# A change to a kernel

A Trainium2 kernel in raw Bass. Each change is traced through the code before it is run; then its result is given, and at the end why.

## The inputs

From the reference program:

~~~python
kernel_name = 'mk_xattn_ffn_d4_seqx_r8_194e41'
~~~

The reference program's inputs, by name, type and shape:

~~~text
x: float32 [64, 128, 128]
ctx_1024: float32 [64, 120, 128]
fside_BxSxS2_0: float32 [64, 128, 120]
mask_Bx1xSxS2_ik1: int32 [64, 1, 128, 120]
mask_BxSxS2_bk1: bool [64, 128, 120]
L0_xattn_Wq: float32 [128, 128]
L0_xattn_bq: float32 [128]
L0_xattn_Wk: float32 [128, 128]
L0_xattn_bk: float32 [128]
L0_xattn_Wv: float32 [128, 128]
L0_xattn_bv: float32 [128]
L0_xattn_Wo: float32 [128, 128]
L0_xattn_bo: float32 [128]
L0_xattn_distance_scaling: float32 []
L0_ffn_weight: float32 [128, 128]
L1_xattn_W_q: float32 [128, 128]
L1_xattn_b_q: float32 [128]
L1_xattn_W_k: float32 [128, 128]
L1_xattn_b_k: float32 [128]
L1_xattn_W_v: float32 [128, 128]
L1_xattn_b_v: float32 [128]
L1_xattn_W_o: float32 [128, 128]
L1_xattn_b_o: float32 [128]
L1_ffn_w1: float32 [512, 128]
L1_ffn_conv_w: float32 [512, 1, 3]
L1_ffn_conv_b: float32 [512]
L1_ffn_w2: float32 [128, 512]
L2_xattn_Wq: float32 [128, 128]
L2_xattn_Wk: float32 [128, 128]
L2_xattn_Wv: float32 [128, 128]
L2_xattn_Wo: float32 [128, 128]
L2_xattn_bo: float32 [128]
L2_ffn_W1: float32 [8, 128, 512]
L2_ffn_b1: float32 [8, 512]
L2_ffn_W2: float32 [8, 512, 128]
L2_ffn_b2: float32 [8, 128]
L3_xattn_Wq: float32 [128, 128]
L3_xattn_bq: float32 [128]
L3_xattn_Wk: float32 [128, 128]
L3_xattn_bk: float32 [128]
L3_xattn_Wv: float32 [128, 128]
L3_xattn_bv: float32 [128]
L3_ffn_ln1_weight: float32 [128]
L3_ffn_ln1_bias: float32 [128]
L3_ffn_ln2_weight: float32 [128]
L3_ffn_ln2_bias: float32 [128]
L3_ffn_qkv_weight: float32 [256, 128]
L3_ffn_proj_weight: float32 [128, 128]
L3_ffn_router_weight: float32 [128, 8]
L3_ffn_moe_w1: float32 [8, 128, 512]
L3_ffn_moe_w2: float32 [8, 512, 128]
~~~

## The kernel

This version passes the check below. Parts that the changes do not touch are left out, as marked.

~~~python
from contextlib import ExitStack
import numpy as np
import concourse.bass as bass
from concourse import mybir
F32 = mybir.dt.float32
BF16 = mybir.dt.bfloat16
F16 = mybir.dt.float16
I32 = mybir.dt.int32
U8 = mybir.dt.uint8
ALU = mybir.AluOpType
ACT = mybir.ActivationFunctionType
AX = mybir.AxisListType
P = 128
NB = 64
NC = 120
NH = 16
DH = P // NH
HG = 4
NG = NH // HG
NE = 8
# ... lines 21 to 24 left out
QSCALE = [float(1.0 / np.sqrt(np.float32(w))) for w in (DH, DH, DH, P, DH)]
MASKED = -(2.0 ** 100)
ROUND = 1.5 * 2.0 ** 23
# ... lines 28 to 31 left out
def build(nc, d, out):
    with ExitStack() as ctx:
        def sb(name, shape, dt=F32):
            return ctx.enter_context(nc.sbuf_tensor(name, shape, dt))
        x = sb("x", [P, NB, P])
        h_all = sb("h_all", [P, NB, P])
# ... lines 38 to 41 left out
        ident, hada, onesf = cpack[:, 0:P], cpack[:, P:2 * P], cpack[:, 2 * P:3 * P]
        groupmask, inmask = cpack[:, 3 * P:3 * P + NG], cpack[:, 3 * P + NG:3 * P + NG + HG]
        descend = cpack[:, 3 * P + NG + HG:3 * P + NG + HG + NE]
        behind = cpack[:, 3 * P + NG + HG + NE:]
        identb = sb("identb", [P, P], BF16)
# ... lines 47 to 57 stand in the diff
        nmr = sb("nmr", [P, NB])
        t1 = sb("t1", [P, NB])
# ... lines 60 to 66 left out
        biasb = sb("biasb", [P, 2, NC], BF16)
        bias2 = sb("bias2", [P, 2, NC], BF16)
# ... lines 69 to 92 stand in the diff
                                      .rearrange("p (b a n) -> p b a n", b=2, a=4) for k in range(4))
        nrm = ex[:, 0, 0:4 * P].rearrange("p (a n) -> p a n", a=4)
        logs = xT_all[:, :, 0:NC]
        wconv = h_all[:, 0:12, :].rearrange("p a n -> p (a n)").rearrange("p (k n) -> p k n", k=3)
        convb = h_all[0:3, 12:14, :].rearrange("p a n -> p (a n)").bitcast(BF16)
# ... lines 98 to 105 left out
        hid = ex[:, :, :].rearrange("p a (c n) -> p a c n", c=FC)
        ra, rb, rc_, rd = (work[:, k, :].rearrange("p (s e) -> p s e", e=NE) for k in range(4))
        selbf = workb[:, 0, :]
        ps = ctx.enter_context(nc.psum_tensor("ps", [P, 8, 512], F32))
        a_ps = [ps[:, 0, :], ps[:, 1, :]]
# ... lines 111 to 124 stand in the diff
        ATT = [0, 1, 2, 3, 4]
        USES = {n: ATT for n in names}
        USES.update({n: [0, 1, 2, 3] for n in ("xn_ready", "xbo_ready", "ctx_in0", "ctx_in1")})
# ... lines 128 to 134 stand in the diff
        USES.update({n: [10, 11] for n in ("f_mm", "f_q", "f_qT", "f_qTs", "f_out", "f_nrm", "f_o")})
        USES.update({n: [11] for n in ("f_act", "f_scale")})
        def nth(name, s, i, k=1, n=1):
            return (USES[name].index(s) * NB + i) * n + k
        def nth_dma(name, s, t):
            return 16 * (USES[name].index(s) * (NB // 2) + t + 1)
        def bc(ap, n):
            return ap.unsqueeze(1).to_broadcast([ap.shape[0], n, ap.shape[1]])
        def bl(ap, n):
            return ap.unsqueeze(2).to_broadcast([ap.shape[0], ap.shape[1], n])
        def high(ap):
            return ap.bitcast(BF16).rearrange("p (n two) -> p n two", two=2)[:, :, 1]
        def item(I, k):
            t, j = I
            return t + (j + k) // 2, (j + k) % 2
        def num(I):
            return 2 * I[0] + I[1]
        def at(tensor, i):
            if isinstance(i, int):
                return tensor[:, i, :]
            return tensor[:, bass.ds(i, 1), :].rearrange("p a n -> p (a n)")
# ... lines 156 to 172 left out
        block = ctx.enter_context(nc.Block())
        N_CONSTS, N_WEIGHTS = 6, 9
        @block.sync
# ... lines 176 to 182 stand in the diff
            for c in range(2):
                part = slice(c * NB // 2, (c + 1) * NB // 2)
                sp.dma_start(x[:, part, :], d["x"][part].rearrange("b s n -> s b n")).then_inc(S[f"x_in{c}"], 16)
# ... lines 186 to 191 left out
            sp.dma_start(ex[0:3, 1, 0:FF], d["convb"].to_broadcast([3, FF])).then_inc(S["weights_in"], 16)
            sp.dma_start(b1c[:], d["b1c"]).then_inc(S["weights_in"], 16)
            sp.dma_start(b2c[:], d["b2c"]).then_inc(S["weights_in"], 16)
            for c in range(4):
                part = slice(c * NB // 4, (c + 1) * NB // 4)
# ... lines 197 to 256 left out
            sp.dma_start(rows[:], d["rows"][5].unsqueeze(0).to_broadcast([P, 2, P])).then_inc(S["stage_w_in"], 16)
            for c in range(4):
                sp.wait_ge(S["u_made"], NB // 16 * (c + 1))
                part = slice(c * NB // 4, (c + 1) * NB // 4)
                sp.dma_start(u_dram[part].rearrange("s b n -> b s n"), xT_all[:, part, :]).then_inc(S["u_out"], 16)
# ... lines 262 to 264 left out
            sp.dma_start(rows[:], d["rows"][6].unsqueeze(0).to_broadcast([P, 2, P])).then_inc(S["stage_w_in"], 16)
            for c in range(4):
                part = slice(c * NB // 4, (c + 1) * NB // 4)
                sp.dma_start(xT_all[:, part, :], y_dram[part].rearrange("s b n -> b s n")).then_inc(S[f"y_in{c}"], 16)
# ... lines 269 to 272 left out
        def _(pe):
            pe.wait_ge(S["setup_dve"], 1)
            pe.transpose(ps[:, 0, 0:64].bitcast(BF16), workb[:, 0, 0:P], identb[:]).then_inc(S["setup_pe"], 1)
            pe.matmul(ps[:, 1, 0:P], onesf, work[:, 3, 0:P], start=True, stop=True)
            pe.matmul(ps[:, 2, 0:2], onesf, sm[:, 0:2], start=True, stop=True).then_inc(S["setup_pe"], 1)
# ... lines 278 to 290 stand in the diff
                    else:
                        pe.wait_ge(S[f"u_in{j}"], 2 * nth_dma("u_in0", s, t))
                    mm = pe.transpose(front[:, 0:P], xn[:, j, :], ident)
                    if s < 4:
                        mm = pe.transpose(front[:, P:P + NC], ctx_sb[:, j, :], ident[0:NC, 0:NC])
                    mm.then_inc(S["T_ready"], 1)
                def kv_src(j):
                    return xcT[:, j, 0:P] if s == 4 else xcT[:, j, P:P + NC]
                def project(I):
                    t, j = I
                    pe.wait_ge(S["xcT_ready"], nth("xcT_ready", s, num(I)))
                    pe.matmul(front[:, 0:P], wm[:, 0, :], xcT[:, j, 0:P], start=True, stop=True)
                    pe.matmul(front[:, P:P + nk], wm[:, 1, :], kv_src(j), start=True, stop=True
# ... lines 304 to 428 stand in the diff
            def wait4(name, s, t, j, back_by=0):
                pe.wait_ge(S[name], nth(name, s, 4 * t + j - back_by))
            def hadamard_ffn():
                def four(name, I, k=3):
                    pe.wait_ge(S[name], nth(name, 10, 4 * num(I) + k))
                def turn(I, used):
                    if used:
                        four("f_xT", item(I, -1))
                    for k in range(4):
                        four("f_nrm", I, k)
                        pe.transpose(ps[:, 0, k * P:(k + 1) * P], nrm4[:, I[1], k, :], ident).then_inc(S["f_T"], 1)
# ... lines 440 to 446 left out
                def turn_rounded(I, used):
                    if used:
                        four("f_qTs", item(I, -1))
                    for k in range(4):
                        four("f_q", I, k)
                        pe.transpose(ps[:, 3, k * 64:(k + 1) * 64].bitcast(BF16),
                                     workb[:, k, I[1] * P:(I[1] + 1) * P], identb[:]).then_inc(S["f_qT"], 1)
# ... lines 454 to 472 left out
            def conv_ffn():
                def turn(I, used):
                    for k in range(2):
                        pair("f_xn", I, k)
                        if used and not k:
                            pair("f_xT", item(I, -1))
                        pe.transpose(ps[:, 6, k * P:(k + 1) * P], xn[:, 2 * I[1] + k, :], ident
                                     ).then_inc(S["f_T"], 1)
# ... lines 481 to 521 left out
                def turn(t, bank):
                    for j in range(4):
                        wait4("f_xn", 12, t, j)
                        if bank is None:
                            wait4("f_xT", 12, t, j, 4)
                        elif not j:
                            wait4("f_xT", 12, t, 3, 4)
                        o = ps[:, j, 0:P] if bank is None else ps[:, bank, j * P:(j + 1) * P]
                        pe.transpose(o, xn[:, j, :], ident).then_inc(S["f_T"], 1)
# ... lines 531 to 571 left out
            def moe():
# ... lines 573 to 586 left out
                def down(t, e):
# ... lines 588 to 590 left out
                    for r in range(4):
                        for c in range(FC):
                            mm = pe.matmul(ps[:, 4 + e % 2, r * P:(r + 1) * P], hid[:, e % 2, c, r * P:(r + 1) * P],
# ... lines 594 to 606 left out
            def turn_all_moe():
                with pe.Fori(0, NB // 4) as t:
                    for j in range(4):
                        wait4("f_xn", 13, t, j)
                        wait4("f_xT", 13, t, j, 4)
                        pe.transpose(ps[:, j, 0:P], xn[:, j, :], ident).then_inc(S["f_T"], 1)
# ... lines 613 to 626 left out
        def _(act):
# ... lines 628 to 630 left out
            def attention(s):
                nk = nkeys(s)
                def copy_turned(I):
                    t, j = I
                    act.wait_ge(S["T_ready"], nth("T_ready", s, num(I)))
                    w = P if s == 4 else P + NC
                    act.copy(xcT[:, j, 0:w], front[:, 0:w]).then_inc(S["xcT_ready"], 1)
# ... lines 638 to 662 stand in the diff
                        return
                    if wait:
                        act.wait_ge(S["T_ready"], nth("T_ready", s, num(I) - 2))
                    act.activation(xn[:, j, :], at(x, num(I)), ACT.Identity, bias=col(nmr, num(I)),
                                   scale=col(rstd, num(I))).then_inc(S["xn_ready"], 1)
# ... lines 668 to 685 stand in the diff
                copy_turned((0, 0))
# ... lines 687 to 693 stand in the diff
                    for j in range(4):
                        act.wait_ge(S["f_T"], nth("f_T", s, 4 * t + j))
                        act.copy(dst(t, j), ps[:, j, 0:P]).then_inc(S["f_xT"], 1)
                return f
            def hadamard_ffn():
                def four(name, I, k=3):
                    act.wait_ge(S[name], nth(name, 10, 4 * num(I) + k))
                def body(I, has):
                    if has(3):
# ... lines 703 to 705 left out
                        for k in range(4):
                            i = 4 * num(new) + k
                            act.activation(nrm4[:, new[1], k, :], at(x, i), ACT.Identity, bias=col(nmr, i),
                                           scale=col(rstd, i)).then_inc(S["f_nrm"], 1)
                    if has(2):
                        far = item(I, 2)
# ... lines 712 to 714 left out
                        for k in range(4):
                            act.copy(nT4[:, far[1], k, :], ps[:, 0, k * P:(k + 1) * P]).then_inc(S["f_xT"], 1)
# ... lines 717 to 725 left out
            def conv_ffn():
                def pair(name, I, k=1):
                    act.wait_ge(S[name], nth(name, 11, 2 * num(I) + k))
                def norm(I, used):
                    for k in range(2):
# ... lines 731 to 733 left out
                        act.activation(nrm[:, 2 * I[1] + k, :], at(x, i), ACT.Identity, bias=col(nmr, i),
                                       scale=col(rstd, i)).then_inc(S["f_nrm"], 1)
# ... lines 736 to 844 left out
        def _(dve):
            chain = [0]
            def link(ins):
                chain[0] += 1
                ins.then_inc(S["dve_step"], 1)
                dve.wait_ge(S["dve_step"], chain[0])
            class Loop:
# ... lines 852 to 854 left out
                def turn(self, t):
                    self.t, self.k = t, 0
# ... lines 857 to 864 left out
            def finish_stats(n):
# ... lines 866 to 871 left out
                dve.tensor_tensor(t2[:], me, mo, ALU.add).then_inc(S["sq_in"], 1)
# ... lines 873 to 875 left out
                ins = dve.scalar_tensor_tensor(nmr[:], t2[:], -0.5, rstd[:], ALU.mult, ALU.mult)
                link_go(ins)
            def link_go(ins):
                go[0] += 1
                ins.then_inc(S["stage_go"], 1)
# ... lines 881 to 886 left out
            def all_stats(src, first, last):
# ... lines 888 to 890 left out
                chain[0] += last - first
                dve.wait_ge(S["dve_step"], chain[0])
            dve.memset(sm[:, 11:12], 1e-9).then_inc(S["tiny_ready"], 1)
            dve.wait_ge(S["consts_in"], 16 * N_CONSTS)
            link(dve.tensor_copy(identb[:], cpack[:, 0:P]))
# ... lines 896 to 909 stand in the diff
                all_stats(x, c * NB // 2, (c + 1) * NB // 2)
            dve.wait_ge(S["weights_in"], 16 * N_WEIGHTS)
            w0, w1, w2 = work[:, 0, 0:P], work[:, 1, :], work[:, 2, :]
            dve.tensor_reduce(sm[:, 0:1], w1, AX.X, ALU.add, apply_absolute_value=True)
# ... lines 914 to 936 left out
            for r in range(2):
                link(dve.scalar_tensor_tensor(bias_left, convb, behind[0:3, r:r + 1], bias_left, ALU.mult, ALU.add))
                link(dve.tensor_copy(convb, bias_left))
            finish_stats(1)
            def attention(s):
# ... lines 942 to 968 stand in the diff
                    for g in groups:
                        dve.wait_ge(S["a_ready"], nth("a_ready", s, i, g + 1, NG))
                        dve.tensor_reduce(negmax[:, j, HG * g:HG * g + HG],
                                          a_ps[g % 2][:, 0:HG * nk].rearrange("p (a n) -> p a n", a=HG),
                                          AX.X, ALU.max, negate=True).then_inc(S["max_ready"], 1)
                def max_parts(I):
# ... lines 975 to 1021 stand in the diff
                    if s < 4:
# ... lines 1023 to 1053 stand in the diff
                if s < 4:
                    chain[0] += NB
                    dve.wait_ge(S["dve_step"], chain[0])
            def quantise(n, src, k0, hi, tmp, dst, mark, hold, out, dequant=False):
# ... lines 1058 to 1069 left out
                for j in range(n):
                    if dequant:
                        ins = dve.tensor_scalar(dst(j), tmp(j), -ROUND, sc[:, k0 + j, 1:2], ALU.add, ALU.mult)
                    else:
                        ins = dve.tensor_scalar(dst(j), tmp(j), -ROUND, None, ALU.add)
                    ins.then_inc(out, 1)
# ... lines 1076 to 1312 left out
        def _(pool):
            def settled():
                pool.sem_inc(S["pool_step"], 1)
            def attention(s):
                nk = nkeys(s)
                def bias(I, used):
                    t, j = I
                    i = num(I)
# ... lines 1321 to 1327 stand in the diff
                        pool.tensor_tensor(biasf[:, j, :], at(logs, i), dscale[:, 0:1].to_broadcast([P, NC]), ALU.mult
                                           ).then_inc(S["biasf_ready"], 1)
                        pool.wait_ge(S["biasf_ready"], nth("biasf_ready", s, i))
                        settled()
# ... lines 1332 to 1337 left out
                        pool.tensor_copy(bias2[:, j, :], biasf[:, j, :]).then_inc(S["bias2_ready"], 1)
# ... lines 1339 to 1342 left out
                    pool.wait_ge(S[f"bias_in{j}"], nth_dma("bias_in0", s, t))
                    raw = braw[:, j, :].bitcast(I32) if s == 1 else braw_u[:, j, :]
# ... lines 1345 to 1368 stand in the diff
                        pool.wait_ge(S["xn_ready"], nth("xn_ready", s, i))
                        pool.tensor_tensor(at(x, i), at(x, i), rows[:, 1, :], ALU.add).then_inc(S["xbo_ready"], 1)
                    if s == 3:
                        pool.wait_ge(S["xn_ready"], nth("xn_ready", s, i))
                def body(I, has):
# ... lines 1374 to 1380 stand in the diff
                bias((0, 0), False)
                steps(pool, body)
            def expert_back():
                for half in range(2):
                    pool.wait_ge(S["f_acc"], NE * (half + 1))
                    with pool.Fori(half * NB // 8, (half + 1) * NB // 8) as t:
                        for j in range(4):
                            pool.wait_ge(S["f_back"], 4 * t + j + 1)
                            settled()
                            pool.tensor_copy(work[:, j, 0:P], at(h_all, 4 * t + j)).then_inc(S["f_cp"], 1)
            def add_hidden():
                with pool.Fori(0, NB // 4) as t:
                    pool.wait_ge(S["y_added"], t + 1)
                    for j in range(4):
                        i = 4 * t + j
                        pool.tensor_tensor(at(x, i), at(x, i), at(h_all, i), ALU.add).then_inc(S["x_added"], 1)
            def keep_turned():
                with pool.Fori(0, NB // 4) as t:
                    for j in range(4):
                        pool.wait_ge(S["f_xT"], nth("f_xT", 13, 4 * t + j))
                        settled()
                        pool.tensor_copy(at(xT_all, 4 * t + j), work[:, j, 0:P]).then_inc(S["f_cp"], 1)
# ... lines 1403 to 1418 left out
def kernel(**inputs):
# ... lines 1420 to 1429 left out
    groupmask = (p[:, None] // (HG * DH) == np.arange(NG)[None]).astype(f)
    inmask = (p[:, None] // DH % HG == np.arange(HG)[None]).astype(f)
    descend = np.broadcast_to(np.arange(NE, 0, -1, dtype=f), (P, NE))
    behind = -(p[:, None] > np.arange(2)[None]).astype(f)
    cpack = np.concatenate([eye, had, np.ones((P, P), f), groupmask, inmask, descend, behind], axis=1)
    causal2 = np.where(p[None] <= p[:, None], 0.0, MASKED).astype(f)
# ... lines 1436 to 1443 stand in the diff
    qkv = a["L3_ffn_qkv_weight"]
    moe_q, moe_k, moe_v = qkv[r + (h % 2) * DH + e], qkv[r + 2 * DH + e], qkv[r + 3 * DH + e]
    z = np.zeros((P, P), f)
    wm = np.stack([np.stack([w.T for w in ws]) for ws in (
# ... lines 1448 to 1453 left out
    cols = np.stack([a["L0_xattn_bq"], a["L0_xattn_bk"], a["L1_xattn_b_q"], a["L1_xattn_b_k"], zr, zr,
                     a["L3_xattn_bq"], a["L3_xattn_bk"], zr, zr], axis=1)
    rows = np.stack([np.stack(v) for v in (
# ... lines 1457 to 1479 left out
~~~

## The check

Each version is built for the chip and then run in the instruction-level simulator with its race detector on. The run must end, and the outputs must be finite and agree with the reference within bounds. A version can fail by a data race, a semaphore race, a deadlock, NaN or inf, wrong values, a read of memory that it has not written, or a refusal by the build. The simulator fills memory that was never written with NaN and refuses most reads of bytes that still belong to an earlier tile. The race detector takes semaphore waits and drains, with what follows from them, as order. Queue order serves between TensorE's matmuls and transposes, except in the row-tile case below; on another engine it does not order a compute instruction's write after an earlier compute instruction's read, whatever the distance. It also counts as data races, when nothing orders them, two engines on one PSUM bank and 32-partition quadrant, reads included; two matmuls from different row tiles of one tiling mode into one bank and quadrant; and two Pool instructions in which different Q7 cores both read or both write the same 16 partitions, the cores being counted from each operand's start partition. A wait on an engine's compute instruction covers its earlier compute instructions. Most reads of SBUF or PSUM bytes last written under another tensor's name are refused, padding included.

## Change 1, to the kernel above

~~~diff
--- before.py
+++ after.py
@@ -47,11 +47,11 @@
         causalb = sb("causalb", [P, 2, P], BF16)
         trib = sb("trib", [P, P], BF16)
         onesb = sb("onesb", [P, P], BF16)
-        selb = sb("selb", [P, NH, P], BF16)
+        selb = sb("selb", [P, HG, P], BF16)
+        onesp = sb("onesp", [P, HG, HG * DH])
         wm = sb("wm", [P, 4, P])
         cols = sb("cols", [P, 10])
-        qscale = sb("qscale", [P, 5, NG])
-        qbias = sb("qbias", [P, 5, NG])
+        qbias = sb("qbias", [P, 5])
         rows = sb("rows", [P, 2, P])
         stats = sb("stats", [P, NB, 6])
         rstd = sb("rstd", [P, NB])
@@ -69,24 +69,20 @@
         bias3 = sb("bias3", [P, 2, NC], BF16)
         xcT = sb("xcT", [P, 2, 2 * P])
         qk = sb("qk", [P, 4, FF])
-        qgrp = qk[:, 0:2, :].rearrange("p a (g n) -> p a g n", g=NG)
+        qs = qk[:, 0:2, 0:P]
         kblk = qk[:, 2:4, :]
-        vf = sb("vf", [P, 2, P])
-        vparts = sb("vparts", [P, 2, NH, 3, DH + 1], BF16)
-        vleft = sb("vleft", [P, P])
-        osum = sb("osum", [P, 2, NH, DH + 1])
+        vpad = sb("vpad", [P, 2, HG, P])
         negmax = sb("negmax", [P, 2, NH])
         mparts = sb("mparts", [P, 2, P], BF16)
         mT = sb("mT", [P, 2, P], BF16)
         ex = sb("ex", [P, 2, NH * P])
-        exl = sb("exl", [P, 2, NH * P], F16)
-        rec = sb("rec", [P, 2, NH])
-        o_sb = sb("o_sb", [P, 2, P])
+        ffb = sb("ffb", [P, 2, NH * P], BF16)
+        rec = sb("rec", [P, 2, P])
         oT = sb("oT", [P, 2, P])
         y_sb = sb("y_sb", [P, 2, P])
         work = qk[:, :, :]
-        workb = exl[:, 0, :].bitcast(BF16).rearrange("p (a n) -> p a n", a=4)
-        qT = exl[:, 1, :].bitcast(BF16).rearrange("p (a n) -> p a n", a=4)
+        workb = ffb[:, 0, :].rearrange("p (a n) -> p a n", a=4)
+        qT = ffb[:, 1, :].rearrange("p (a n) -> p a n", a=4)
         xqT = sb("xqT", [P, 4, P + 2])
         sc = sb("sc", [P, 8, 4])
         nrm4, nT4, round4, scaled4 = (ex[:, k // 2, (k % 2) * 1024:(k % 2 + 1) * 1024]
@@ -111,14 +107,14 @@
         b_ps = [ps[:, 2:4, :].rearrange("p a n -> p (a n)"), ps[:, 4:6, :].rearrange("p a n -> p (a n)")]
         front, back = ps[:, 6, :], ps[:, 7, :]
         mT_ps = ps[:, 0, 0:64].bitcast(BF16)
-        oT_ps = ps[:, 1, 0:P]
+        num_ps, den_ps, v_ps, o_ps = (back[:, k * P:(k + 1) * P] for k in range(4))
         u_dram = nc.dram_tensor("u_dram", [NB, P, P], F32, kind="Internal").ap()
         y_dram = nc.dram_tensor("y_dram", [NB, P, P], F32, kind="Internal").ap()
         names = """consts_in weights_in stage_w_in u_out ctx_in0 ctx_in1 bias_in0 bias_in1 u_in0 u_in1
             y_out0 y_out1 y_in0 y_in1 y_in2 y_in3 moe_w_in out_done stage_go sq_in sq_out dve_step setup_dve setup_pe
-            xn_ready T_ready xcT_ready proj_ready vproj_ready vf_ready v1_ready vleft_ready v2_ready vparts_ready osum_ready el_ready q_ready k_ready bln_ready
+            xn_ready T_ready xcT_ready proj_ready vproj_ready vpad_ready q_ready k_ready bln_ready
             biasf_ready bias_ready bleft_ready bias2_ready bias3_ready a_ready max_ready mparts_ready mT_out mT_ready b_ready e_ready pv_ready rec_ready eps_ready
-            o_ready oT_out oT_ready wo_ready xbo_ready x_done
+            o_ready wo_ready xbo_ready x_done
             f_nrm f_o f_scale q0_step scaled qx_step qh_step f_xn f_T f_xT f_mm f_q f_qT f_qTs f_out f_act f_up f_gelu f_down f_acc f_cp f_back f_backT
             f_lg f_copied h_ready un_ready hn_ready hn_scaled u_made y_added x_added x_in0 x_in1 dist_in0 dist_in1 dist_in2 dist_in3 tiny_ready pool_step route_dve route_pe route_act ffn2_done sp_step""".split()
         S = {n: ctx.enter_context(nc.semaphore(n)) for n in names}
@@ -128,7 +124,7 @@
         USES.update({n: [0, 1, 3] for n in ("bias_ready",)})
         USES.update({n: [1, 3] for n in ("bias_in0", "bias_in1")})
         USES.update({n: [0] for n in ("bln_ready", "biasf_ready", "bleft_ready", "bias2_ready", "bias3_ready")})
-        USES.update({n: [0, 1, 2, 4] for n in ("oT_out", "oT_ready", "wo_ready", "rec_ready")})
+        USES.update({n: [3] for n in ("eps_ready",)})
         USES.update({n: [4] for n in ("u_in0", "u_in1", "y_out0", "y_out1")})
         USES.update({n: [10, 11, 12, 13] for n in ("f_T", "f_xT")})
         USES.update({n: [11, 12, 13] for n in ("f_xn",)})
@@ -176,7 +172,7 @@
         def _(sp):
             sp.dma_start(cpack[:], d["cpack"]).then_inc(S["consts_in"], 16)
             sp.dma_start(h_all[:, 32:36, :], d["bpack"]).then_inc(S["consts_in"], 16)
-            sp.dma_start(h_all[:, 36:36 + NH, :], d["selpack"]).then_inc(S["consts_in"], 16)
+            sp.dma_start(h_all[:, 36:36 + HG, :], d["selpack"]).then_inc(S["consts_in"], 16)
             sp.dma_start(cols[:], d["cols"]).then_inc(S["consts_in"], 16)
             sp.dma_start(dscale[:], d["dscale"].to_broadcast([P, 1])).then_inc(S["consts_in"], 16)
             sp.dma_start(router[:], d["router"]).then_inc(S["consts_in"], 16)
@@ -278,13 +274,12 @@
             def attention(s):
                 nk = nkeys(s)
                 bias = {0: biasb, 1: biasb, 3: biasb}.get(s)
-                def turn(I, first=False, out_read=False):
+                def turn(I, first=False):
                     t, j = I
                     i = num(I)
-                    if out_read and s != 3:
-                        pe.wait_ge(S["x_done"], nth("x_done", s, i - 4))
                     if not first:
-                        pe.wait_ge(S["vf_ready"], nth("vf_ready", s, i - 1))
+                        pe.wait_ge(S["q_ready"], nth("q_ready", s, i - 1))
+                        pe.wait_ge(S["k_ready"], nth("k_ready", s, i - 1))
                     if s < 4:
                         pe.wait_ge(S["xn_ready"], nth("xn_ready", s, i))
                         pe.wait_ge(S[f"ctx_in{j}"], nth_dma("ctx_in0", s, t))
@@ -304,125 +299,115 @@
                               ).then_inc(S["proj_ready"], 1)
                 def project_v(I):
                     t, j = I
-                    pe.wait_ge(S["q_ready"], nth("q_ready", s, num(I)))
-                    pe.wait_ge(S["k_ready"], nth("k_ready", s, num(I)))
-                    pe.matmul(front[0:nk, 2 * P:3 * P], kv_src(j), wm[:, 2, :], start=True, stop=True
+                    pe.matmul(v_ps[0:nk, :], kv_src(j), wm[:, 2, :], start=True, stop=True
                               ).then_inc(S["vproj_ready"], 1)
-                def scores_by_query(I, first, groups):
+                def scores_by_query(I, first, half):
                     t, j = I
                     i = num(I)
-                    if 0 in groups:
+                    if half == 0:
                         pe.wait_ge(S["q_ready"], nth("q_ready", s, i))
                         pe.wait_ge(S["k_ready"], nth("k_ready", s, i))
                         if bias is not None:
                             pe.wait_ge(S["bias_ready"], nth("bias_ready", s, i))
                     b = biasb[:, j, 0:nk] if bias is not None else causalb[:, (0 if s == 2 else 1), 0:nk]
-                    for g in groups:
-                        if not (first and g < 2):
-                            pe.wait_ge(S["max_ready"], nth("max_ready", s, i, g - 1, NG))
-                        pe.matmul(a_ps[g % 2][:, 0:HG * nk], identb[:], bc(b, HG), start=True, stop=False)
-                        pe.matmul(a_ps[g % 2][:, 0:HG * nk], high(qgrp[:, j, g, :]),
-                                  high(kblk[:, j, 0:HG * nk]), start=False, stop=True
-                                  ).then_inc(S["a_ready"], 1)
+                    for c in range(2):
+                        if half or not first:
+                            pe.wait_ge(S["max_ready"], nth("max_ready", s, i, 2 * half + c - 2, NG))
+                        pe.matmul(a_ps[c][:, 0:HG * nk], identb[:], bc(b, HG), start=True, stop=False)
+                    for c in range(2):
+                        g = 2 * half + c
+                        of = slice(g * 32, g * 32 + 32)
+                        pe.matmul(a_ps[c][:, 0:HG * nk], high(qs[of, j, :]), high(kblk[of, j, 0:HG * nk]),
+                                  start=False, stop=True).then_inc(S["a_ready"], 1)
                 def turn_max(I):
                     t, j = I
                     pe.wait_ge(S["mparts_ready"], nth("mparts_ready", s, num(I), 2, 2))
                     pe.transpose(mT_ps, mparts[:, j, :], identb[:]).then_inc(S["mT_out"], 1)
-                def scores_by_key(I, first, k):
+                def bank(g):
+                    return b_ps[g // 2][0:nk, (g % 2) * 512:(g % 2) * 512 + 512]
+                def scores_by_key(I, first):
                     t, j = I
                     i = num(I)
-                    if s == 0 and k == 0:
+                    if s == 0:
                         pe.wait_ge(S["bias3_ready"], nth("bias3_ready", s, i))
-                    if k % 2 == 0 and not first:
-                        pe.wait_ge(S["e_ready"], nth("e_ready", s, i - 1, k // 2 + 1, 2))
-                    o = b_ps[k // 2][0:nk, (k % 2) * 512:(k % 2) * 512 + 512]
                     b = biasb[:, j, 0:nk] if bias is not None else causalb[:, (0 if s == 2 else 1), 0:nk]
-                    pe.matmul(o, b, bc(identb[:], NG), start=True, stop=False, skip_group_check=True)
-                    if s == 0:
-                        for part in (bias2, bias3):
-                            pe.matmul(o, part[:, j, :], bc(identb[:], NG), start=False, stop=False,
-                                      skip_group_check=True)
-                    pe.matmul(o, kblk[:, j, k * nk:(k + 1) * nk], qgrp[:, j, :, :], start=False, stop=False,
-                              skip_group_check=True)
-                def less_max(I, k):
-                    t, j = I
-                    if k == 0:
-                        pe.wait_ge(S["mT_ready"], nth("mT_ready", s, num(I)))
-                    o = b_ps[k // 2][0:nk, (k % 2) * 512:(k % 2) * 512 + 512]
+                    parts = [b, bias2[:, j, :], bias3[:, j, :]] if s == 0 else [b]
                     for g in range(NG):
-                        mm = pe.matmul(o[:, g * P:(g + 1) * P], selb[:, HG * g + k, 0:nk], mT[:, j, :],
-                                       start=False, stop=True, skip_group_check=True)
-                    if k % 2:
-                        mm.then_inc(S["b_ready"], 1)
-                def values(I, first, half):
+                        if g % 2 == 0 and not first:
+                            pe.wait_ge(S["e_ready"], nth("e_ready", s, i - 1, g // 2 + 1, 2))
+                        for n, part in enumerate(parts):
+                            pe.matmul(bank(g), part, bc(identb[:], HG), start=n == 0, stop=False, skip_group_check=True)
+                    for k in range(HG):
+                        for g in range(NG):
+                            of = slice(g * 32, g * 32 + 32)
+                            pe.matmul(bank(g)[:, k * P:(k + 1) * P], kblk[of, j, k * nk:(k + 1) * nk], qs[of, j, :],
+                                      start=False, stop=False, skip_group_check=True)
+                def less_max(I):
+                    t, j = I
+                    pe.wait_ge(S["mT_ready"], nth("mT_ready", s, num(I)))
+                    for k in range(HG):
+                        for g in range(NG):
+                            of = slice(g * 32, g * 32 + 32)
+                            mm = pe.matmul(bank(g)[:, k * P:(k + 1) * P], selb[of, k, 0:nk], mT[of, j, :],
+                                           start=False, stop=True, skip_group_check=True)
+                    mm.then_inc(S["b_ready"], 1)
+                def values(I, first):
                     t, j = I
                     i = num(I)
-                    if half == 0:
-                        pe.wait_ge(S["vparts_ready"], nth("vparts_ready", s, i))
-                        if not first:
-                            pe.wait_ge(S["osum_ready"], nth("osum_ready", s, i - 1))
-                    pe.wait_ge(S["el_ready"], nth("el_ready", s, i, half + 1, 2))
-                    for block in range(8 * half, 8 * half + 8):
-                        h = block % NG * HG + block // NG
-                        o, q = back[:, h * 27:h * 27 + 27], slice(block * P, (block + 1) * P)
-                        v = vparts[0:nk, j, h, :, :].rearrange("p a e -> p (a e)")
-                        pe.matmul(o, high(ex[0:nk, j, q]), v, start=True, stop=False)
-                        mm = pe.matmul(o, exl[0:nk, j, q], v, start=False, stop=True)
-                    if half:
-                        mm.then_inc(S["pv_ready"], 1)
-                def turn_out(I):
+                    pe.wait_ge(S["vpad_ready"], nth("vpad_ready", s, i))
+                    if not first:
+                        pe.wait_ge(S["o_ready"], nth("o_ready", s, i - 1))
+                    pe.wait_ge(S["e_ready"], nth("e_ready", s, i, 2, 2))
+                    for part in range(2):
+                        for k in range(HG):
+                            for g in range(NG):
+                                of = slice(g * 32, g * 32 + 32)
+                                h = g * HG + k
+                                v = vpad[0:nk, j, k, of] if part == 0 else onesp[0:nk, k, :]
+                                mm = pe.matmul((num_ps, den_ps)[part][of, :], v, ex[0:nk, j, h * P:(h + 1) * P],
+                                               start=part == 0 and k == 0, stop=k == HG - 1, skip_group_check=True)
+                    mm.then_inc(S["pv_ready"], 1)
+                def project_out(I, v_read):
+                    t, j = I
+                    if v_read:
+                        pe.wait_ge(S["vpad_ready"], nth("vpad_ready", s, num(I) + 2))
+                    pe.wait_ge(S["o_ready"], nth("o_ready", s, num(I)))
                     if s == 3:
-                        return
-                    t, j = I
-                    pe.wait_ge(S["o_ready"], nth("o_ready", s, num(I)))
-                    pe.transpose(oT_ps, o_sb[:, j, :], ident).then_inc(S["oT_out"], 1)
-                def project_out(I):
-                    if s == 3:
-                        return
-                    t, j = I
-                    pe.wait_ge(S["oT_ready"], nth("oT_ready", s, num(I)))
-                    pe.matmul(front[:, 3 * P:4 * P], oT[:, j, :], wm[:, 3, :], start=True, stop=True
-                              ).then_inc(S["wo_ready"], 1)
+                        mm = pe.transpose(o_ps, oT[:, j, :], ident)
+                    else:
+                        mm = pe.matmul(o_ps, oT[:, j, :], wm[:, 3, :], start=True, stop=True)
+                    mm.then_inc(S["wo_ready"], 1)
                 def body(I, has):
                     now, done, last, nxt, far = I, item(I, -2), item(I, -1), item(I, 1), item(I, 2)
-                    first = not has(-1)
                     if has(0):
-                        scores_by_key(now, first, 0)
                         turn_max(now)
-                        scores_by_key(now, first, 1)
+                        scores_by_key(now, not has(-1))
+                        less_max(now)
+                    if has(1):
+                        scores_by_query(nxt, False, 0)
                     if has(-2):
-                        turn_out(done)
-                    if has(0):
-                        less_max(now, 0)
-                        less_max(now, 1)
-                        scores_by_key(now, first, 2)
+                        project_out(done, has(0))
+                    if has(2):
+                        turn(far)
+                    if has(1):
+                        scores_by_query(nxt, False, 1)
+                    if has(-2):
+                        pe.wait_ge(S["x_done"], nth("x_done", s, num(done)))
+                    elif has(0):
+                        pe.wait_ge(S["vpad_ready"], nth("vpad_ready", s, num(now)))
                     if has(1):
                         project_v(nxt)
-                    if has(-2):
-                        project_out(done)
-                    if has(1):
-                        scores_by_query(nxt, False, (0, 1))
-                    if has(0):
-                        less_max(now, 2)
                     if has(-1):
-                        values(last, not has(-2), 0)
-                    if has(2):
-                        turn(far, False, has(-2))
-                    if has(0):
-                        scores_by_key(now, first, 3)
-                        less_max(now, 3)
-                    if has(1):
-                        scores_by_query(nxt, False, (2, 3))
+                        values(last, not has(-2))
                     if has(2):
                         project(far)
-                    if has(-1):
-                        values(last, not has(-2), 1)
                 pe.wait_ge(S["stage_go"], GO[s])
                 pe.wait_ge(S["stage_w_in"], W_IN[s])
                 turn((0, 0), True)
                 project((0, 0))
                 project_v((0, 0))
-                scores_by_query((0, 0), True, range(NG))
+                scores_by_query((0, 0), True, 0)
+                scores_by_query((0, 0), True, 1)
                 turn((0, 1))
                 project((0, 1))
                 steps(pe, body)
@@ -638,25 +623,17 @@
                 def scale_q(I):
                     t, j = I
                     act.wait_ge(S["proj_ready"], nth("proj_ready", s, num(I)))
-                    for g in range(NG):
-                        ins = act.activation(qgrp[:, j, g, :], front[:, 0:P], ACT.Identity,
-                                             bias=qbias[:, s, g:g + 1], scale=qscale[:, s, g:g + 1])
-                    ins.then_inc(S["q_ready"], 1)
+                    act.activation(qs[:, j, :], front[:, 0:P], ACT.Identity, bias=qbias[:, s:s + 1],
+                                   scale=QSCALE[s]).then_inc(S["q_ready"], 1)
                 def copy_max(I):
                     t, j = I
                     act.wait_ge(S["mT_out"], nth("mT_out", s, num(I)))
                     act.copy(mT[:, j, :], mT_ps).then_inc(S["mT_ready"], 1)
                 def exps(I, c):
                     t, j = I
-                    act.wait_ge(S["b_ready"], nth("b_ready", s, num(I), c + 1, 2))
+                    act.wait_ge(S["b_ready"], nth("b_ready", s, num(I)))
                     act.activation(ex[0:nk, j, c * 1024:(c + 1) * 1024], b_ps[c][0:nk, :], ACT.Exp
                                    ).then_inc(S["e_ready"], 1)
-                def copy_out(I):
-                    t, j = I
-                    if s == 3:
-                        return
-                    act.wait_ge(S["oT_out"], nth("oT_out", s, num(I)))
-                    act.copy(oT[:, j, :], oT_ps).then_inc(S["oT_ready"], 1)
                 def norm_in(I, wait=True):
                     t, j = I
                     if s == 4:
@@ -668,18 +645,15 @@
                 def body(I, has):
                     if has(0):
                         copy_max(I)
-                    if has(-2):
-                        copy_out(item(I, -2))
+                    if has(1):
+                        scale_q(item(I, 1))
                     if has(0):
                         exps(I, 0)
+                        exps(I, 1)
                     if has(3):
                         norm_in(item(I, 3))
                     if has(2):
                         copy_turned(item(I, 2))
-                    if has(0):
-                        exps(I, 1)
-                    if has(2):
-                        scale_q(item(I, 2))
                 act.wait_ge(S["stage_go"], GO[s])
                 norm_in((0, 0), False)
                 norm_in((0, 1), False)
@@ -687,7 +661,6 @@
                 norm_in((1, 0))
                 scale_q((0, 0))
                 copy_turned((0, 1))
-                scale_q((0, 1))
                 steps(act, body)
             def turned(s, dst):
                 def f(t):
@@ -896,14 +869,15 @@
             dve.tensor_copy(causalb[:], h_all[:, 32:34, :])
             dve.tensor_copy(trib[:], h_all[:, 34, :])
             dve.tensor_copy(onesb[:], h_all[:, 35, :])
-            dve.tensor_copy(selb[:], h_all[:, 36:36 + NH, :])
+            dve.tensor_copy(selb[:], h_all[:, 36:36 + HG, :])
             dve.memset(mparts[:], 0.0)
-            link(dve.memset(vparts[:], 0.0))
-            dve.memset(vparts[:, :, :, 0, DH:DH + 1], 1.0)
+            link(dve.memset(onesp[:], 0.0))
+            for k in range(HG):
+                dve.memset(onesp[:, k, k * DH:(k + 1) * DH], 1.0)
+            dve.memset(vpad[:], 0.0)
             dve.memset(xqT[:], 0.0)
             for s in range(5):
-                dve.tensor_scalar(qscale[:, s, :], groupmask, QSCALE[s], None, ALU.mult)
-                dve.tensor_scalar(qbias[:, s, :], groupmask, cols[:, 2 * s:2 * s + 1], QSCALE[s], ALU.mult, ALU.mult)
+                dve.tensor_scalar(qbias[:, s:s + 1], cols[:, 2 * s:2 * s + 1], QSCALE[s], None, ALU.mult)
             link(dve.scalar_tensor_tensor(dscale[:], dscale[:], -1.0, dscale[:], ALU.mult, ALU.min))
             for c in range(2):
                 dve.wait_ge(S[f"x_in{c}"], 16)
@@ -942,27 +916,22 @@
                 nk = nkeys(s)
                 def keys(I):
                     t, j = I
+                    dve.wait_ge(S["proj_ready"], nth("proj_ready", s, num(I)))
                     dve.wait_ge(S["q_ready"], nth("q_ready", s, num(I)))
-                    dve.wait_ge(S["proj_ready"], nth("proj_ready", s, num(I)))
                     dve.scalar_tensor_tensor(
                         kblk[:, j, 0:HG * nk].rearrange("p (a n) -> p a n", a=HG), bc(front[:, P:P + nk], HG),
                         cols[:, 2 * s + 1:2 * s + 2], bl(inmask, nk), ALU.add, ALU.mult
                     ).then_inc(S["k_ready"], 1)
-                def values_in(I, used, out=False):
-                    t, j = I
-                    if used:
-                        dve.wait_ge(S["vparts_ready"], nth("vparts_ready", s, num(I) - 2))
-                    if out:
-                        dve.wait_ge(S["wo_ready"], nth("wo_ready", s, num(I) - 3))
+                def values_in(I):
+                    t, j = I
                     dve.wait_ge(S["vproj_ready"], nth("vproj_ready", s, num(I)))
-                    dve.tensor_tensor(vf[0:nk, j, :], front[0:nk, 2 * P:3 * P], rows[0:nk, 0, :], ALU.add
-                                      ).then_inc(S["vf_ready"], 1)
-                def low_parts(I, c):
-                    t, j = I
-                    dve.wait_ge(S["e_ready"], nth("e_ready", s, num(I), c + 1, 2))
-                    e = ex[0:nk, j, c * 1024:(c + 1) * 1024]
-                    dve.tensor_tensor(exl[0:nk, j, c * 1024:(c + 1) * 1024], e, high(e), ALU.subtract
-                                      ).then_inc(S["el_ready"], 1)
+                    by_head = "p (c k e) -> p c k e", {"c": NG, "k": HG}
+                    for k in range(HG):
+                        ins = dve.tensor_tensor(
+                            vpad[0:nk, j, k, :].rearrange(by_head[0], **by_head[1])[:, :, k, :],
+                            v_ps[0:nk, :].rearrange(by_head[0], **by_head[1])[:, :, k, :],
+                            rows[0:nk, 0, :].rearrange(by_head[0], **by_head[1])[:, :, k, :], ALU.add)
+                    ins.then_inc(S["vpad_ready"], 1)
                 def maxima(I, groups):
                     t, j = I
                     i = num(I)
@@ -975,47 +944,41 @@
                     t, j = I
                     i = num(I)
                     dve.wait_ge(S["max_ready"], nth("max_ready", s, i, NG, NG))
-                    hi, low, whole = mparts[:, j, 0:NH], mparts[:, j, NH:2 * NH], negmax[:, j, :]
-                    dve.tensor_copy(hi, whole).then_inc(S["mparts_ready"], 1)
-                    dve.wait_ge(S["mparts_ready"], nth("mparts_ready", s, i, 1, 2))
-                    dve.tensor_tensor(low, whole, hi, ALU.subtract
-                                      ).then_inc(S["mparts_ready"], 1)
+                    by_group = mparts[:, j, :].rearrange("p (g r) -> p g r", g=NG)
+                    hi, low = by_group[:, :, 0:HG], by_group[:, :, HG:2 * HG]
+                    whole = negmax[:, j, :].rearrange("p (g k) -> p g k", g=NG)
+                    if s == 3:
+                        dve.tensor_scalar(hi, whole, -MASKED / 2, None, ALU.min).then_inc(S["mparts_ready"], 1)
+                        dve.wait_ge(S["mparts_ready"], nth("mparts_ready", s, i, 1, 2))
+                        dve.scalar_tensor_tensor(low, whole, -MASKED / 2, hi, ALU.min, ALU.subtract
+                                                 ).then_inc(S["mparts_ready"], 1)
+                    else:
+                        dve.tensor_copy(hi, whole).then_inc(S["mparts_ready"], 1)
+                        dve.wait_ge(S["mparts_ready"], nth("mparts_ready", s, i, 1, 2))
+                        dve.tensor_tensor(low, whole, hi, ALU.subtract).then_inc(S["mparts_ready"], 1)
                 def divide(I):
                     t, j = I
                     i = num(I)
                     dve.wait_ge(S["pv_ready"], nth("pv_ready", s, i))
-                    pv = osum[:, j, :, :]
-                    dve.tensor_reduce(pv, back[:, 0:NH * 27].rearrange("p (h a e) -> p h e a", h=NH, a=3),
-                                      AX.X, ALU.add).then_inc(S["osum_ready"], 1)
-                    dve.wait_ge(S["osum_ready"], nth("osum_ready", s, i))
+                    den = den_ps
                     if s == 3:
-                        dve.tensor_scalar(rec[:, j, :], pv[:, :, 8], 1e-6, None, ALU.add).then_inc(S["eps_ready"], 1)
-                        dve.wait_ge(S["eps_ready"], nth_o(i, 1))
-                        dve.reciprocal(rec[:, j, :], rec[:, j, :]).then_inc(S["eps_ready"], 1)
-                        dve.wait_ge(S["eps_ready"], nth_o(i, 2))
-                        dve.scalar_tensor_tensor(rec[:, j, :], negmax[:, j, :], -MASKED / 2, rec[:, j, :],
-                                                 ALU.is_lt, ALU.mult).then_inc(S["eps_ready"], 1)
-                        dve.wait_ge(S["eps_ready"], nth_o(i, 3))
-                    else:
-                        dve.reciprocal(rec[:, j, :], pv[:, :, 8]).then_inc(S["rec_ready"], 1)
-                        dve.wait_ge(S["rec_ready"], nth("rec_ready", s, i))
-                    dve.tensor_tensor(o_sb[:, j, :].rearrange("p (h e) -> p h e", e=DH), pv[:, :, 0:DH],
-                                      bl(rec[:, j, :], DH), ALU.mult).then_inc(S["o_ready"], 1)
-                def nth_o(i, k):
-                    return i * 3 + k
+                        dve.tensor_scalar(rec[:, j, :], den_ps, 1e-6, None, ALU.add).then_inc(S["eps_ready"], 1)
+                        dve.wait_ge(S["eps_ready"], nth("eps_ready", s, i))
+                        den = rec[:, j, :]
+                    dve.reciprocal(rec[:, j, :], den).then_inc(S["rec_ready"], 1)
+                    dve.wait_ge(S["rec_ready"], nth("rec_ready", s, i))
+                    dve.tensor_tensor(oT[:, j, :], num_ps, rec[:, j, :], ALU.mult).then_inc(S["o_ready"], 1)
                 def add_out(I):
                     t, j = I
                     i = num(I)
-                    if s == 3:
-                        dve.wait_ge(S["o_ready"], nth("o_ready", s, i))
-                        ins = dve.tensor_tensor(at(x, i), o_sb[:, j, :], at(x, i), ALU.add)
-                    elif s < 3:
+                    if s < 4:
                         dve.wait_ge(S["wo_ready"], nth("wo_ready", s, i))
-                        dve.wait_ge(S["xbo_ready"], nth("xbo_ready", s, i))
-                        ins = dve.tensor_tensor(at(x, i), front[:, 3 * P:4 * P], at(x, i), ALU.add)
+                        if s < 3:
+                            dve.wait_ge(S["xbo_ready"], nth("xbo_ready", s, i))
+                        ins = dve.tensor_tensor(at(x, i), o_ps, at(x, i), ALU.add)
                     else:
                         dve.wait_ge(S["wo_ready"], nth("wo_ready", s, i))
-                        ins = dve.tensor_copy(y_sb[:, j, :], front[:, 3 * P:4 * P])
+                        ins = dve.tensor_copy(y_sb[:, j, :], o_ps)
                     ins.then_inc(S["x_done"], 1)
                 def new_stats(I):
                     i = num(I)
@@ -1023,31 +986,26 @@
                         dve.wait_ge(S["x_done"], nth("x_done", s, i))
                         bn(i).then_inc(S["dve_step"], 1)
                 def body(I, has):
-                    done, last, nxt = item(I, -2), item(I, -1), item(I, 1)
+                    done, nxt = item(I, -2), item(I, 1)
                     if has(-2):
                         divide(done)
+                    if has(0):
+                        values_in(I)
                     if has(1):
                         keys(nxt)
-                    if has(-1):
-                        low_parts(last, 0)
                     if has(1):
-                        values_in(nxt, has(-1), has(-2) and s != 3)
+                        maxima(nxt, (0, 1))
                     if has(-2):
                         if s == 4 and has(-4):
                             dve.wait_ge(S[f"y_out{done[1]}"], 2 * nth_dma("y_out0", 4, done[0] - 1))
                         add_out(done)
-                    if has(-1):
-                        low_parts(last, 1)
-                    if has(1):
-                        maxima(nxt, (0, 1))
-                    if has(-2):
-                        new_stats(done)
                     if has(1):
                         maxima(nxt, (2, 3))
                         max_parts(nxt)
+                    if has(-2):
+                        new_stats(done)
                 dve.wait_ge(S["stage_w_in"], W_IN[s])
                 keys((0, 0))
-                values_in((0, 0), False)
                 maxima((0, 0), range(NG))
                 max_parts((0, 0))
                 steps(dve, body)
@@ -1321,7 +1279,7 @@
                     if s not in (0, 1, 3):
                         return
                     if used:
-                        pool.wait_ge(S["b_ready"], nth("b_ready", s, i - 2, 2, 2))
+                        pool.wait_ge(S["b_ready"], nth("b_ready", s, i - 2))
                     if s == 0:
                         pool.wait_ge(S["bln_ready"], nth("bln_ready", s, i))
                         settled()
@@ -1345,24 +1303,6 @@
                     settled()
                     pool.tensor_scalar(biasb[:, j, :], raw, 0.0, MASKED, ALU.is_equal, ALU.mult
                                        ).then_inc(S["bias_ready"], 1)
-                def split_v(I, used):
-                    t, j = I
-                    i = num(I)
-                    v = vf[0:nk, j, :].rearrange("p (h e) -> p h e", e=DH)
-                    left = vleft[0:nk, :].rearrange("p (h e) -> p h e", e=DH)
-                    v1, v2, v3 = (vparts[0:nk, j, :, k, 0:DH] for k in range(3))
-                    pool.wait_ge(S["vf_ready"], nth("vf_ready", s, i))
-                    if used:
-                        pool.wait_ge(S["pv_ready"], nth("pv_ready", s, i - 2))
-                    settled()
-                    pool.tensor_copy(v1, v).then_inc(S["v1_ready"], 1)
-                    pool.wait_ge(S["v1_ready"], nth("v1_ready", s, i))
-                    pool.tensor_tensor(left, v, v1, ALU.subtract).then_inc(S["vleft_ready"], 1)
-                    pool.wait_ge(S["vleft_ready"], nth("vleft_ready", s, i))
-                    settled()
-                    pool.tensor_copy(v2, left).then_inc(S["v2_ready"], 1)
-                    pool.wait_ge(S["v2_ready"], nth("v2_ready", s, i))
-                    pool.tensor_tensor(v3, left, v2, ALU.subtract).then_inc(S["vparts_ready"], 1)
                 def add_bo(I):
                     i = num(I)
                     if s < 3:
@@ -1374,7 +1314,6 @@
                     if has(1):
                         bias(item(I, 1), has(-1))
                     if has(0):
-                        split_v(I, has(-2))
                         add_bo(I)
                 pool.wait_ge(S["stage_go"], GO[s])
                 pool.wait_ge(S["stage_w_in"], W_IN[s])
@@ -1436,8 +1375,8 @@
     causal4 = np.where((p[None] // NB == p[:, None] // NB) & (p[None] <= p[:, None]), 0.0, MASKED).astype(f)
     tri = (p[:, None] < p[None]).astype(f)
     bpack = np.stack([causal2, causal4, tri, np.ones((P, P), f)], axis=1)
-    sel = ((p[:, None] < 2 * NH) & (p[:, None] % NH == np.arange(NH)[None])).astype(f)
-    selpack = np.ascontiguousarray(np.broadcast_to(sel[:, :, None], (P, NH, P)))
+    sel = ((p[:, None] % 32 < 2 * HG) & (p[:, None] % HG == np.arange(HG)[None])).astype(f)
+    selpack = np.ascontiguousarray(np.broadcast_to(sel[:, :, None], (P, HG, P)))
     h = np.arange(P) // DH
     r = (h // 2) * 4 * DH
     e = np.arange(P) % DH
~~~

### Trace

1. The diff, in its order.
- Buffers: `selb` shrinks to `[P, HG, P]`; `onesp`, `vpad` and `ffb` arrive; `qscale`, `vf`, `vparts`, `vleft`, `osum`, `exl` and `o_sb` go; `qbias` becomes `[P, 5]`; `rec` becomes `[P, 2, P]`; `qs` is the first P columns of `qk[:, 0:2]`.
- PSUM: `num_ps, den_ps, v_ps, o_ps` are four quarters of bank 7.
- Semaphores: `vf_ready`, the split chain, `osum_ready`, `el_ready`, `oT_out` and `oT_ready` go; `vpad_ready` is new; `b_ready` is now one per item.
- SP and host: `selpack` has 4 slices, with rows per 32-partition group.
- PE: `turn`, `project_v`, `scores_by_query`, `scores_by_key`, `less_max`, `values`, `project_out` and `body` are rewritten.
- ACT: `scale_q` is one instruction and `copy_out` goes.
- DVE: `values_in`, `max_parts`, `divide`, `add_out` and `body` change.
- Pool: `split_v` goes and the `b_ready` count changes.

2. Setup. Does `onesp` get written before use? `link(dve.memset(onesp[:], 0.0))` waits for the zeros, then four slices of 8 columns get 1.0. `vpad` is zeroed whole, so the columns that `values_in` never writes hold 0. `selpack` of 4 slices fits `h_all[:, 36:40, :]`, and `selb` copies the same range. The unwritten-read suspicion closes here.

3. Row tiles. Group g uses partitions 32g to 32g+31 of `qs`, `kblk`, `selb` and `mT`. In `scores_by_key` and `less_max` it writes `bank(g)`, which is bank 2+g, so the four row tiles write banks 2, 3, 4 and 5. In `scores_by_query`, g=0 goes to bank 0 and g=1 to bank 1; in half 1, g=2 goes to bank 0 and g=3 to bank 1. Do g=0 and g=2 meet in bank 0? The only thing between them, apart from bias matmuls on all 128 rows, is the `max_ready` wait, which step 6 counts.

4. Values in bank 7. For each g, `start` is true only at part 0, k 0. The Trainium skill's PSUM page says that a first matmul clears the bits of the whole 2 KiB bank over the quadrants written, so `den_ps` in quadrant g has clear bits and its first matmul overwrites. The eight matmuls per g run without another `start` in that quadrant. The four g are column tiles in four quadrants, with the same nk rows. Row 32g+8k+e of `num_ps` and of `den_ps` both belong to head 4g+k, so the division matches.

5. Bank 7 shared between PE and DVE. Does `project_out(done)` write while DVE reads `v_ps` of `now`? It waits for `vpad_ready` at `num(done) + 2`, which is `now`, and for `o_ready`. Does `project_v(nxt)` write while `add_out(done)` reads? `x_done` of `done` is awaited first. Does `values(last)` write while `values_in(nxt)` reads? On DVE that read stands in the next trip, after `divide` of that same item, which waits for its `pv_ready`. Ordered in all three cases.

6. `max_ready` counts. `nth` gives `(index * NB + i) * n + k`. `maxima` waits for `a_ready` with k = g+1 and increments `max_ready` once per group, so the read of group g of item i is finished at 4i+g+1 within the stage. `max_parts` confirms this by waiting for k = NG for all four. The new wait is `nth("max_ready", s, i, 2 * half + c - 2, NG)`; with g = 2*half + c that is 4i+g-2. The removed line had `g - 1`. The bank of group g was last read for group g-2, which finishes at 4i+(g-2)+1 = 4i+g-1. The new count is therefore one lower than the read it should cover.

7. Does another wait cover it in half 0? Counts are 4i-2 and 4i-1, where 4i-1 and 4i are needed. In `body`, `turn_max(now)` comes first and waits for `mparts_ready` of `now`, item i-1; DVE reaches that increment after waiting for all four maxima of i-1. `less_max(now)` also waits for `mT_ready`, so ACT has read `mT_ps` in bank 0. Half 0 is covered.

8. Half 1, first trip, s=0, i=0. `scores_by_query((0, 0), True, 0)` makes both group matmuls increment `a_ready`, to 1 and 2. Half 1 then runs `if half or not first`, with c=0: the count is 0+0, so `wait_ge(max_ready, 0)` passes at once. The next instruction is `pe.matmul(a_ps[0]..., identb[:], ..., start=True, stop=False)`, overwriting bank 0. DVE, released by `a_ready` >= 1, runs `dve.tensor_reduce` over `a_ps[0]`. No printed line stands between the two halves here. For c=1 the count is 1, which covers the read of bank 0 but not that of bank 1, finished at 2. So the bias matmul into bank 1 also meets a read in flight.

9. Half 1 in a middle trip, nxt = 10. Between the halves PE runs `project_out(done)`, waiting for `vpad_ready` of item 9 and `o_ready` of item 8, then `turn(far)`, waiting for `q_ready` and `k_ready` of item 10 and for `xn_ready` and `ctx_in`. DVE order is `divide`, `values_in`, `keys(nxt)`, `maxima(nxt, (0, 1))`, `add_out`. Every DVE increment in that list precedes the maxima, so none shows that the read of bank 0 is done. The wait for c=0 is 40, met by item 9; group 0 of item 10 needs 41. The gap exists here too, up to the last `nxt`, item 63, where 252 is awaited and 253 is needed.

10. Could the simulator's timing hide it? In step 8 nothing orders the matmul after the read, and the detector counts waits, not distance. PE write and DVE read share bank 0 in all four quadrants, and the skill's PSUM page says the hardware does not arbitrate such a pair but raises a collision.

11. Remaining places. `front` is rewritten by `turn` only after `q_ready` and `k_ready` of the item before. `keys` waits for `q_ready`, so ACT and DVE do not read bank 6 together. `exps` reads banks 2 to 5 after `b_ready`, and PE refills each pair after the matching `e_ready`. Pool refills `biasb` after `b_ready` of i-2, whose increment is on the last `less_max` matmul. No further fault appears.

12. Weighing. Operands, partition starts and accumulation bits hold up. The wait of half 1 is one short, uncovered from the very first item on every schedule, and it lets PE overwrite score banks 0 and 1 while DVE takes maxima from them. Wrong maxima might follow, but the unordered access is met first. The forecast is a data race on PSUM bank 0 in the attention prologue.

Verdict before the run: it fails with a data race (chance of passing: 4 in 100).

### Result

The version failed with a data race.

~~~text
PsumBankConflict: PSUM bank conflict (core 0): DVE READ(ps) and the earlier PE WRITE(ps) both use PSUM bank 0, partitions 0-31, and nothing orders them: the earlier instruction is PE instruction #13 and engine DVE is only synchronized with PE instructions through #11.
Prior Instruction I-826 :  PE Matmult wait:S[max_ready]>=0 out=[dt.float32@ps_set:[[4096, 128], [1, 480]]] in=[dt.bfloat16@biasb_set:[[240, 128], [0, 4], [1, 120]], dt.bfloat16@identb_set:[[128, 128], [1, 128]]] start_tensor_calc=True stop_tensor_calc=False tile_size=(128, 128) tile_position=(0, 0) 
Current Instruction I-13933 : DVE TensorReduce wait:S[a_ready]>=1 out=[dt.float32@negmax_set:[[32, 128], [1, 4]]] in=[dt.float32@ps_set:[[4096, 128], [120, 4], [1, 120]]] op=AluOpType.max axis=AxisListType.X negate=True  update:S[max_ready]++1
~~~

## Trying a fix

Steps 6 and 8 found this fault: I-826 is the bias matmul of half 1, `max_ready>=0`, and I-13933 the group 0 maximum, `a_ready>=1`, on bank 0. The repair must supply 4i+g-1 with g = 2 * half + c, which also cures bank 1.

~~~diff
--- before.py
+++ after.py
@@ -313,5 +313,5 @@
                     for c in range(2):
                         if half or not first:
-                            pe.wait_ge(S["max_ready"], nth("max_ready", s, i, 2 * half + c - 2, NG))
+                            pe.wait_ge(S["max_ready"], nth("max_ready", s, i, 2 * half + c - 1, NG))
                         pe.matmul(a_ps[c][:, 0:HG * nk], identb[:], bc(b, HG), start=True, stop=False)
                     for c in range(2):
~~~

Half 1 now awaits 4i+1 and 4i+2, exactly the reads of groups 0 and 1, which also separates the row tiles sharing banks 0 and 1. A deadlock is the new risk, but DVE takes those maxima before `add_out` and after waits on work that PE has already issued; half 0 awaits counts of the item before. The bank 7 handovers and accumulation bits hold on recount. Left-out lines and numerical bounds remain the main doubt. Chance of passing: 87 in 100.

The patched version passed the check.

The run confirms the new counts: the race is gone and no deadlock or second fault shows, though the patched version was not run on a chip. The patch cures the fault for banks 0 and 1 without extra order. It gives up only the too early bias matmuls of half 1; the new row tiles, `vpad`, and the sharing of bank 7 all stay. No other printed place needs the same mend.

## Why change 1 failed

The deciding rule, that no two engines may be on one PSUM bank and quadrant at once, comes from the message and the Trainium skill's PSUM page. That page says colliding reads mostly return wrong data and an error is raised, so a run on a chip would go wrong when the accesses overlap (not run). Before the change, `g - 1` supplied the count, and only groups 0 and 1 of the first item skipped it.

The trace in hindsight. The forecast was right, by the true cause; steps 6 and 8 decided it.

Step 3, "The only thing between them, apart from bias matmuls", is incomplete: in `body`, `project_out(done)` and `turn(far)` also stand between the halves.

Step 9, "`o_ready` of item 8": for nxt = 10, now is 9 and done is 7, so the wait is for item 7; `vpad_ready` of item 9 is right. Also in step 9, "Every DVE increment in that list precedes the maxima": the `x_done` of `add_out` follows `maxima(nxt, (0, 1))`, though PE waits for it only after half 1.

The pass of the patched version supports the closures of steps 5 and 11 under this check.

To carry over. When a change regroups a loop around a rotating PSUM bank, recompute, for the first item and for a middle one, which increment marks the end of the bank's previous read, and compare it with the new wait's count. A count that is too low is safe only where another wait or a drain, or what follows from them, covers that read, and a target of 0 passes at once.
